# A change to a kernel

A Trainium2 kernel in raw Bass. Each change is traced through the code before it is run; then its result is given, and at the end why.

## The inputs

From the reference program:

~~~python
kernel_name = 'mk_hybrid_d1_jaxref_r8_3c020f'
~~~

The reference program's inputs, by name, type and shape:

~~~text
L0_attn_a_hidden_states: float32 [4, 512, 128]
L0_attn_a_rms1_w: float32 [128]
L0_attn_a_rms2_w: float32 [128]
L0_attn_a_in_proj_w: float32 [128, 512]
L0_attn_a_conv_w: float32 [256, 1, 4]
L0_attn_a_conv_b: float32 [256]
L0_attn_a_x_proj_w: float32 [256, 96]
L0_attn_a_dt_proj_w: float32 [64, 256]
L0_attn_a_dt_proj_b: float32 [256]
L0_attn_a_A_log: float32 [256, 16]
L0_attn_a_D_skip: float32 [256]
L0_attn_a_out_proj_w: float32 [256, 128]
L0_attn_a_router_w: float32 [128, 8]
L0_attn_a_Wg: float32 [8, 128, 512]
L0_attn_a_Wu: float32 [8, 128, 512]
L0_attn_a_Wd: float32 [8, 512, 128]
L0_attn_b_W_dq: float32 [64, 128]
L0_attn_b_W_uq: float32 [128, 64]
L0_attn_b_W_dkv: float32 [64, 128]
L0_attn_b_W_uk: float32 [128, 64]
L0_attn_b_W_uv: float32 [128, 64]
L0_attn_b_W_o: float32 [128, 128]
L0_ffn_w_gate: int32 [384, 128]
L0_ffn_w_up: int32 [384, 128]
L0_ffn_w_down: int32 [128, 384]
~~~

## The kernel

This version passes the check below. Parts that the changes do not touch are left out, as marked.

~~~python
from contextlib import ExitStack
import concourse.bass as bass
from concourse import mybir
F32 = mybir.dt.float32
BF16 = mybir.dt.bfloat16
I32 = mybir.dt.int32
U32 = mybir.dt.uint32
ALU = mybir.AluOpType
ACT = mybir.ActivationFunctionType
AX = mybir.AxisListType.X
P = 128
EPS = 1e-5
NEG = -1.0e38
class Chain:
    def __init__(self, eng, sem):
        self.eng, self.sem, self.n = eng, sem, 0
    def link(self, ins):
        self.n += 1
        ins.then_inc(self.sem, 1)
        self.eng.wait_ge(self.sem, self.n)
def build(nc, x_in, rms1_w, rms2_w, in_proj_w, conv_w, conv_b, x_proj_w, dt_proj_w, dt_proj_b,
          A_log, D_skip, out_proj_w, router_w, Wg, Wu, Wd, W_dq, W_uq, W_dkv, W_uk, W_uv, W_o,
          w_gate, w_up, w_down, out):
    NB, L, D = x_in.shape
    NT = NB * L // P
    TB = L // P
    DI = in_proj_w.shape[1] // 2
    CT = DI // P
    NS = A_log.shape[1]
# ... lines 30 to 36 left out
    NH, HS = 16, D // 16
    HG = 4
    HB = 2
    HL = HB * L
    QS = float(HS) ** -0.5
# ... lines 42 to 46 left out
    with ctx:
        def sb(name, shape, dt=F32):
            return ctx.enter_context(nc.sbuf_tensor(name, shape, dt))
        def sem(name):
            return ctx.enter_context(nc.semaphore(name))
        ps = ctx.enter_context(nc.psum_tensor("ps", [P, 8, 512], F32))
        def bank(k, n=1):
            return ps[:, k, :] if n == 1 else ps[:, k:k + n, :]
# ... lines 55 to 57 left out
        xT = sb("xT", [P, 2, L])
        stats = sb("stats", [P, NT, 6])
        mv = sb("mv", [P, NT, 2])
        small = sb("small", [P, 4, NT])
        ident = sb("ident", [P, P])
        cmask = sb("cmask", [P, L])
        identb = sb("identb", [P, P], BF16)
        kmask = sb("kmask", [P, P], BF16)
        neghalf = sb("neghalf", [P, NT])
        moew = sb("moew", [P, 2, 3, FF])
# ... lines 68 to 78 stand in the diff
        wtok = sb("wtok", [P, NT, NE])
        iota8 = sb("iota8", [P, NE])
        wqq = sb("wqq", [P, D])
        junk_r = sb("junk_r", [P, 2 * TB])
# ... lines 83 to 89 stand in the diff
            n = 1
            for s in shape:
                n *= s
            words = n if dt != BF16 else n // 2
            a = arena[:, at[0]:at[0] + words]
            at[0] += words
            assert at[0] <= ARENA, at[0]
            if dt != F32:
                a = a.bitcast(dt)
            names = " ".join(f"a{i}" for i in range(len(shape)))
            if len(shape) == 1:
                return a
            return a.rearrange(f"p ({names}) -> p {names}", **{f"a{i}": s for i, s in enumerate(shape)})
# ... lines 103 to 114 left out
        sel = carve([2 * NS, P], BF16)
# ... lines 116 to 124 left out
        bc3 = carve([HL], BF16)
# ... lines 126 to 131 left out
        at[0] = scan_from
        bs = carve([2, HL])
# ... lines 134 to 140 stand in the diff
        wflt = carve([3, HID])
        adq, auq, adkv, auk, auv, ao = (carve([P]) for _ in range(6))
# ... lines 143 to 145 left out
        hh = carve([2, FT, L])
        at[0] = 0
# ... lines 148 to 160 stand in the diff
        s_x = [sem(f"x_loaded{b}") for b in range(NB)]
        s_w = sem("mamba_weights_loaded")
# ... lines 163 to 171 left out
        s_wpc = sem("weight_prep_copied")
# ... lines 173 to 183 left out
        s_dts = sem("dt_ready")
        s_bc3 = sem("bc_split_ready")
# ... lines 186 to 191 stand in the diff
        s_dl = sem("delta_ready")
        s_dx = sem("dx_ready")
        s_bps = sem("b_broadcast_done")
        s_cps = sem("c_broadcast_done")
        s_bs = sem("b_copied")
# ... lines 197 to 199 left out
        s_hc = sem("hC_ready")
        s_ys = sem("y_summed")
# ... lines 202 to 226 left out
        s_fd = sem("ffn_down_done")
        s_fa = sem("ffn_added")
# ... lines 229 to 244 stand in the diff
        s_ot = sem("o_copied")
        s_ott = sem("o_transposed")
        s_ya = sem("attn_added")
        block = ctx.enter_context(nc.Block())
        def wait(eng, s, n):
            if not isinstance(n, int) or n > 0:
# ... lines 251 to 256 stand in the diff
                 (w2c[:, :], rms2_w.rearrange("(p o) -> p o", o=1)),
                 (ipw[:, :], in_proj_w), (dtw[0:RK, :], dt_proj_w), (rw[:, :], router_w),
# ... lines 259 to 261 left out
        for e in range(CT):
            rows = x_proj_w[e * P:e * P + P, :]
# ... lines 264 to 267 left out
        def turn(rows, cols=P):
# ... lines 269 to 272 left out
        for src, dst in ((0, wgT), (1, wuT), (2, None)):
# ... lines 274 to 278 left out
        prep += [(turn(QL), auq[:, 0:QL], ident[:], True, auqT[0:QL, :], 0),
                 (turn(P), ao[:, :], ident[:], True, aoT[:, :], 0),
                 (turn(P), adq[0:QL, :], auqT[0:QL, :], False, wqq[:], n0 + 1),
                 (turn(P), auqT[0:QL, :], adq[0:QL, :], False, aqqT[:, :], n0 + 1),
                 (turn(KVL), auk[:, 0:KVL], aqqT[:, :], False, akT[0:KVL, :], n0 + 4),
                 (turn(KVL), auv[:, 0:KVL], aoT[:, :], False, av[0:KVL, :], n0 + 2),
# ... lines 285 to 295 stand in the diff
            sp.sem_inc(s_acc, 2)
            for b in range(NB):
                sp.dma_start(x[:, tiles(b), :], xd[b]).then_inc(s_x[b], 16)
            for dst, src in (
# ... lines 300 to 304 left out
            ):
                sp.dma_start(dst, src).then_inc(s_aw, 16)
            with sp.Fori(0, NE // 2) as pair:
                e0 = pair * 2
                for k in range(2):
                    sp.wait_ge(s_dn, e0 * 4 + 4 * (k + 1))
                    e = e0 + k
                    for i, w in enumerate((Wg, Wu)):
                        sp.dma_start(moew[:, k, i, :],
# ... lines 314 to 319 stand in the diff
            sp.wait_ge(s_out, 16 * NB)
        @block.gpsimd
        def _(pool):
            G = nc.gpsimd
            ch = Chain(pool, s_pch)
            G.memset(ident[:], 0.0)
# ... lines 326 to 333 stand in the diff
            G.affine_select(out=cmask[:, L - P:L], in_=cmask[:, L - P:L], compare_op=ALU.is_ge, fill=NEG,
                            base=0, pattern=[[-1, P]], channel_multiplier=1)
            G.affine_select(out=kmask[:], in_=kmask[:], compare_op=ALU.is_ge, fill=NEG,
                            base=0, pattern=[[1, P]], channel_multiplier=-1)
            G.iota(iota8[:], pattern=[[1, NE]], base=0, channel_multiplier=0,
                   allow_small_or_imprecise_dtypes=True)
# ... lines 340 to 357 stand in the diff
                G.tensor_tensor(small[:, 2, col:col + width], small[:, src, col:col + width],
                                neghalf[:, col:col + width], ALU.pow).then_inc(s_rstd, 1)
            for h in range(HB):
                for c in range(HB):
                    b = HB * h + c
                    powers(5 * h + 2 * c + 1, TB * b, TB)
                    powers(5 * h + 2 * c + 2, TB * b, TB)
                for c in range(HB):
                    pool.wait_ge(s_dl, HB * h + c + 1)
                    G.tensor_tensor(dx[:, :, c * L:c * L + L], delta[:, :, c * L:c * L + L],
                                    xc[:, :, c * L:c * L + L], ALU.mult).then_inc(s_dx, 1)
                pool.wait_ge(s_dx, HB * h + HB)
                with pool.Fori(0, NS // 2) as pair:
                    n0 = pair * 2
                    for k in range(2):
                        n = n0 + (h * NS + k)
                        pool.wait_ge(s_bs, n + 1)
                        for e in range(CT):
                            pool.wait_ge(s_scan, 2 * n + e + 1)
# ... lines 377 to 385 stand in the diff
            ch = Chain(act, s_ach)
            for dst, src in loads:
                act.dma_start(dst, src).then_inc(s_w, 16)
            S.preload_act_table(ACT.Exp)
            act.wait_ge(s_w, 16 * len(loads))
            S.activation(aneg[:, :, :], aneg[:, :, :], ACT.Exp).then_inc(s_aexp, 1)
            act.wait_ge(s_aw, 16 * 9)
            S.copy(wflt[:, :, :], wint[:, :, :]).then_inc(s_wflt, 1)
            for h in range(HB):
                for c in range(HB):
                    b = HB * h + c
                    act.wait_ge(s_tr, b + 1)
                    S.activation(xT[:, c, :], bank(c), ACT.Copy, scale=w1c[:, 0:1]).then_inc(s_xT, 1)
                for c in range(HB):
                    b = HB * h + c
                    banks = ((2, 3, 4, 5), (6, 7, 0, 1))[c]
                    for e in range(CT):
                        act.wait_ge(s_ip, 4 * b + e + 1)
                        S.copy(xip[:, c, e, 4:4 + L], bank(banks[e])).then_inc(s_xi, 1)
                    for e in range(CT):
                        act.wait_ge(s_ip, 4 * b + 2 + e + 1)
                        S.activation(zs[:, e, c * L:c * L + L], bank(banks[2 + e]), ACT.Silu).then_inc(s_zs, 1)
                for c in range(HB):
                    b = HB * h + c
                    for e in range(CT):
                        act.wait_ge(s_cv, 2 * b + e + 1)
                        S.activation(xc[:, e, c * L:c * L + L], bank((2, 6)[c] + e), ACT.Silu,
                                     bias=convb[:, e:e + 1]).then_inc(s_xc, 1)
# ... lines 414 to 442 left out
                S.activation(small_r(h), small_r(h), ACT.Exp).then_inc(s_re, 1)
            act.wait_ge(s_wt, HB)
            S.preload_act_table(ACT.Silu)
            with act.Fori(0, NE // 2) as pair:
                e0 = pair * 2
                for j in range(2 * NB):
                    for f in range(FT):
# ... lines 450 to 452 left out
                        S.activation(sg[:, f % 2, :], bank(f % 2), ACT.Silu).then_inc(s_sg, 1)
            def ffn(p):
                for b in range(NB):
                    q = p * NB + b
                    act.wait_ge(s_ft, q + 1)
                    S.copy(xT[:, b % 2, :], bank(6 + b % 2)).then_inc(s_fxT, 1)
                    for f in range(HT):
                        m = q * HT + f
                        act.wait_ge(s_fg, m + 1)
                        wait(act, s_fh, m - 1)
                        S.activation(fsg[:, m % 2, :], bank(m % 2), ACT.Silu, scale=DQ).then_inc(s_fs, 1)
            ffn(0)
# ... lines 465 to 504 stand in the diff
            V = nc.vector
            ch = Chain(dve, s_dch)
            count = {"var": 0}
            def moments(src, b, n=TB):
                t0 = TB * b
                for j in range(n):
                    last = V.bn_stats(stats[:, t0 + j, :], src[:, t0 + j, :])
# ... lines 512 to 515 left out
            def power(n):
                count["var"] += 1
                n.then_inc(s_var, 1)
                dve.wait_ge(s_rstd, count["var"])
# ... lines 520 to 527 left out
            V.tensor_copy(identb[:], ident[:])
            V.tensor_copy(sel[:, :, :], selr[:, :].unsqueeze(2).to_broadcast([P, 2 * NS, P]))
            for e in range(CT):
                for k in range(DC):
                    V.tensor_scalar(convd[:, e, k, :], ident[:], convw[:, e, k:k + 1], None, ALU.mult)
                last = V.tensor_scalar(dskd[:, e, :], ident[:], dsk[:, e:e + 1], None, ALU.mult)
            last.then_inc(s_dconst, 1)
            for n, (src, _, _, _, dst, _) in enumerate(prep):
                dve.wait_ge(s_wp, n + 1)
                if n == NPREP - 2:
# ... lines 538 to 549 stand in the diff
                    sl = slice(TB * b, TB * b + TB)
                    dve.wait_ge(s_x[b], 16)
                    moments(x, b)
                    power(V.tensor_scalar(small[:, 1, sl], mv[:, sl, 1], EPS, None, ALU.add))
# ... lines 554 to 566 left out
                for c in range(HB):
                    b = HB * h + c
                    cs = slice(c * L, c * L + L)
                    src = ps[0:96, (5, 1)[c], :]
# ... lines 571 to 577 left out
                for c in range(HB):
# ... lines 579 to 583 left out
                    V.scalar_tensor_tensor(u[:, c, :, :], v[:, c, :, :], -1.0, v[:, c, :, :],
                                           ALU.mult, ALU.min).then_inc(s_v, 1)
                for c in range(HB):
                    b = HB * h + c
                    dve.wait_ge(s_u, b + 1)
                    V.scalar_tensor_tensor(delta[:, :, c * L:c * L + L], v[:, c, :, :], 0.0, u[:, c, :, :],
                                           ALU.max, ALU.add).then_inc(s_dl, 1)
# ... lines 591 to 594 left out
                with dve.Fori(0, NS // 2) as pair:
                    n0 = pair * 2
                    for k in range(2):
                        n = n0 + (h * NS + k)
                        for e in range(CT):
                            dve.wait_ge(s_da, 2 * n + e + 1)
                            dve.wait_ge(s_dbx, 2 * n + e + 5)
                            dve.wait_ge(s_hc, 2 * n + e + 1)
                            V.tensor_tensor_scan(hst[:, e, :], dA[:, k, e, :], dBx[:, k, e, :], 0.0,
                                                 ALU.mult, ALU.add).then_inc(s_scan, 1)
                        dve.wait_ge(s_cps, n + 1)
# ... lines 606 to 616 stand in the diff
                    b = HB * h + c
                    dve.wait_ge(s_op, b + 1)
                    V.tensor_tensor(r[:, tiles(b), :], bank(4 + c).rearrange("p (j d) -> p j d", j=TB),
                                    r[:, tiles(b), :], ALU.add).then_inc(s_r, 1)
                dve.wait_ge(s_r, HB * h + HB)
                sl = slice(2 * TB * h, 2 * TB * h + 2 * TB)
# ... lines 623 to 637 left out
                V.tensor_tensor(sc, lg, m8.unsqueeze(2).to_broadcast([P, NTH, NE]), ALU.subtract).then_inc(s_rx, 1)
# ... lines 639 to 655 left out
            with dve.Fori(0, NE // 2) as pair:
# ... lines 657 to 664 left out
                def add(j):
# ... lines 666 to 680 left out
            def layernorm(b, k, done):
                sl = slice(TB * b, TB * b + TB)
# ... lines 683 to 688 left out
            def ffn(p):
                def head(b):
                    if p == 0:
                        ch.link(V.tensor_tensor(x[:, tiles(b), :], x[:, tiles(b), :], r[:, tiles(b), :], ALU.add))
                    else:
                        dve.wait_ge(s_ya, TB * (b + 1))
                    wait(dve, s_ft, p * NB + b - 1)
                    layernorm(b, b % 2, s_fn)
                def hid(b, f):
# ... lines 698 to 700 left out
                    if f == 0:
                        wait(dve, s_fd, p * NB + b - 1)
                    V.tensor_tensor(fhh[:, b % 2, f, :], fsg[:, m % 2, :], bank(2 + m % 2), ALU.mult).then_inc(s_fh, 1)
                def add(b):
                    q = p * NB + b
                    dve.wait_ge(s_fd, q + 1)
                    V.scalar_tensor_tensor(x[:, tiles(b), :], bank(4 + b % 2).rearrange("p (j d) -> p j d", j=TB),
                                           DQ * DQ, x[:, tiles(b), :], ALU.mult, ALU.add).then_inc(s_fa, 1)
                head(0)
                for b in range(NB):
                    if b + 1 < NB:
                        head(b + 1)
                    for f in range(HT):
                        hid(b, f)
                        if f == 1 and b:
                            add(b - 1)
# ... lines 717 to 766 stand in the diff
            T = nc.tensor
            def mm(o, l, rr, start=True, stop=True):
                return T.matmul(o, l, rr, start=start, stop=stop)
            pe.wait_ge(s_const, 2)
            pe.wait_ge(s_wflt, 1)
            pe.wait_ge(s_aw, 16 * 9)
# ... lines 773 to 779 stand in the diff
                    pe.wait_ge(s_rx, h)
                for c in range(HB):
                    b = HB * h + c
                    pe.wait_ge(s_nb, b + 1)
                    for j in range(TB):
                        last = T.transpose(ps[:, c, j * P:j * P + P], nb[:, c, j, :], ident[:])
                    last.then_inc(s_tr, 1)
                pe.wait_ge(s_xT, HB * h + HB)
                for c in range(HB):
                    banks = ((2, 3, 4, 5), (6, 7, 0, 1))[c]
                    for m in range(4):
                        mm(bank(banks[m]), ipw[:, m * P:m * P + P], xT[:, c, :]).then_inc(s_ip, 1)
# ... lines 792 to 812 left out
                for c in range(HB):
                    b = HB * h + c
                    pe.wait_ge(s_dts, b + 1)
                    for e in range(CT):
                        mm(bank((2, 6)[c] + e), dtw[0:RK, e * P:e * P + P], dts[0:RK, c, :]).then_inc(s_dtp, 1)
                pe.wait_ge(s_v, HB * h + HB)
                pe.wait_ge(s_bc3, HB * h + HB)
# ... lines 820 to 853 stand in the diff
                        for e in range(CT):
                            last = mm(ps[:, 4 + c, j * P:j * P + P], zs[:, e, c * L + j * P:c * L + j * P + P],
# ... lines 856 to 897 left out
            def ffn(p):
# ... lines 899 to 905 left out
                def gate_up(b, f):
                    m = (p * NB + b) * HT + f
                    wait(pe, s_fh, m - 1)
                    mm(bank(m % 2), wgT[:, f * P:f * P + P], xT[:, b % 2, :]).then_inc(s_fg, 1)
                    mm(bank(2 + m % 2), wuT[:, f * P:f * P + P], xT[:, b % 2, :]).then_inc(s_fu, 1)
                def down(b):
                    q = p * NB + b
                    pe.wait_ge(s_fh, q * HT + HT)
                    wait(pe, s_fa, q - 1)
# ... lines 915 to 927 left out
                            down(b - 1)
# ... lines 929 to 1017 stand in the diff
_INS = ["L0_attn_a_" + n for n in _INS] + ["L0_attn_b_" + n for n in
# ... lines 1019 to 1021 left out
def kernel(**inputs):
# ... lines 1023 to 1027 left out
    arrays, args = {}, []
    for name in _INS:
        a = _np.ascontiguousarray(inputs[name])
        arrays[f"in_{name}"] = a
        args.append(nc.dram_tensor(f"in_{name}", a.shape, _mybir.dt.from_np(a.dtype), kind="ExternalInput").ap())
# ... lines 1033 to 1036 left out
~~~

## The check

Each version is built for the chip and then run in the instruction-level simulator with its race detector on. The run must end, and the outputs must be finite and agree with the reference within bounds. A version can fail by a data race, a semaphore race, a deadlock, NaN or inf, wrong values, a read of memory that it has not written, or a refusal by the build. The simulator fills memory that was never written with NaN and refuses most reads of bytes that still belong to an earlier tile.

## Change 1, to the kernel above

~~~diff
--- before.py
+++ after.py
@@ -68,11 +68,8 @@
         wgT = sb("wgT", [P, HID])
         wuT = sb("wuT", [P, HID])
         wdT = sb("wdT", [P, HT, D])
-        wqm = sb("wqm", [P, HG, D])
         mT = sb("mT", [P, D])
         vx = sb("vx", [P, D])
-        hmask = sb("hmask", [P, HG])
-        hone = sb("hone", [P, HG])
         w1c = sb("w1c", [P, 1])
         w2c = sb("w2c", [P, 1])
         rw = sb("rw", [P, NE])
@@ -83,7 +80,7 @@
         rmax = sb("rmax", [P, 2 * TB, 8])
         ridx = sb("ridx", [P, 2 * TB, 8], U32)
         req = sb("req", [P, 2, 2 * TB, NE])
-        ARENA = 35 * 1024
+        ARENA = 38 * 1024
         arena = sb("arena", [P, ARENA])
         at = [0]
         def carve(shape, dt=F32):
@@ -134,7 +131,7 @@
         dA = carve([2, CT, HL])
         dBx = carve([2, CT, HL])
         hst = carve([CT, HL])
-        hC = carve([CT, HL])
+        hC = carve([2, CT, HL])
         assert v_to <= at[0]
         at[0] = scan_from
         wint = carve([3, HID], I32)
@@ -148,13 +145,20 @@
         fsg = carve([2, L])
         fhh = carve([2, HT, L])
         at[0] = 0
-        qm = carve([HG, L])
-        qa = carve([2, HG, L])
-        km = carve([2, HG, L])
-        vv = carve([2, TB, NH, 32])
-        pt = carve([2, HG, L])
-        ot = carve([HG, L])
-        zm = carve([TB, HG, P])
+        QR = 7 * HS
+        MR = QR + 3
+        qq = carve([NB, NH // 2, L], BF16)
+        kk = carve([NB, NH // 2, L], BF16)
+        vv = carve([NB, TB, NH, 32])
+        pt = carve([2, 4, L])
+        ot = carve([4, L])
+        qp = carve([2, 3, L], BF16)
+        qr = carve([2, L])
+        nm = carve([2, TB, NH])
+        nr = carve([2, TB, NH])
+        m3 = carve([2, TB, 3, NH], BF16)
+        mrow = carve([2, L], BF16)
+        onesr = carve([NH // 2, L], BF16)
         junk = carve([2, L])
         rs = carve([TB, NH])
         yn = carve([TB, D])
@@ -186,6 +190,8 @@
         s_dtp = sem("dt_proj_done")
         s_v = sem("softplus_input_ready")
         s_aexp = sem("exp_A_ready")
+        s_ones = sem("ones_placed")
+        s_vv1 = sem("values_cleared")
         s_vv0 = sem("attn_buffers_cleared")
         s_rs = sem("reciprocal_sum_ready")
         s_u = sem("softplus_log_ready")
@@ -229,16 +235,19 @@
         s_an = sem("attn_normalised")
         s_at = sem("attn_transposed")
         s_axT = sem("attn_xT_ready")
-        s_aq = sem("attn_q_done")
-        s_ak = sem("attn_k_done")
+        s_aq = sem("attn_qk_done")
         s_av = sem("attn_v_done")
-        s_qm = sem("q_masked")
-        s_km = sem("k_masked")
+        s_qh = sem("first_part_ready")
+        s_qr = sem("rest_ready")
+        s_qp = sem("parts_ready")
+        s_qk = [sem(f"qk_rows_placed{b}") for b in range(NB)]
         s_vv = sem("v_ready")
         s_s1 = sem("scores_q_major")
         s_mx = sem("row_max_ready")
-        s_zq = sem("q_with_max_done")
-        s_qa = sem("q_with_max_ready")
+        s_m3 = sem("max_parts_ready")
+        s_mt = sem("max_transposed")
+        s_mr = sem("max_rows_ready")
+        s_mp = [sem(f"max_rows_placed{b}") for b in range(NB)]
         s_s2 = sem("scores_k_major")
         s_ex = sem("exp_done")
         s_pv = sem("pv_done")
@@ -251,6 +260,7 @@
                 eng.wait_ge(s, n)
         def tiles(b):
             return slice(TB * b, TB * b + TB)
+        max_rows = bank(7).bitcast(BF16)[0:3 * NH, 0:L]
         def small_r(h):
             return wtok[:, 2 * TB * h:2 * TB * h + 2 * TB, :]
         loads = [(w1c[:, :], rms1_w.rearrange("(p o) -> p o", o=1)),
@@ -285,11 +295,30 @@
                  (turn(P), adkv[0:KVL, :], akT[0:KVL, :], False, mT[:], n0 + 5),
                  (turn(P), adkv[0:KVL, :], av[0:KVL, :], False, vx[:], n0 + 6)]
         NPREP = len(prep)
+        PAIRS, UNITS, LAG = NH // 2, (NH // 4) * TB, 2
+        steps = [("project", 0), ("project", 1)]
+        for a in range(NB * PAIRS + PAIRS + LAG):
+            b, j = divmod(a, PAIRS)
+            if b < NB:
+                steps.append(("maxima", b, j))
+                if j == PAIRS - 1:
+                    steps.append(("place_max", b))
+                if j == 3 and b + 2 < NB:
+                    steps.append(("project", b + 2))
+            for c in (2 * (a - PAIRS - LAG), 2 * (a - PAIRS - LAG) + 1):
+                if 0 <= c < NB * UNITS:
+                    steps.append(("unit", c))
+                    if c % UNITS == UNITS - 1:
+                        steps.append(("finish", c // UNITS))
+        def attend(**parts):
+            for name, *args in steps:
+                if name in parts:
+                    parts[name](*args)
         @block.sync
         def _(sp):
             sp.sem_inc(s_dbx, 4)
             sp.sem_inc(s_scan, 4)
-            sp.sem_inc(s_ys, 2)
+            sp.sem_inc(s_ys, 4)
             sp.sem_inc(s_hc, 2)
             sp.sem_inc(s_hm, 2)
             sp.sem_inc(s_dn, 8)
@@ -314,6 +343,24 @@
                                      w[bass.ds(e, 1), :, :].rearrange("e p f -> (e p) f")).then_inc(s_mw[k], 16)
                     sp.dma_start(moew[:, k, 2, :].rearrange("p (t d) -> p t d", t=FT),
                                  Wd[bass.ds(e, 1), :, :].rearrange("e (t p) d -> p (e t) d", p=P)).then_inc(s_mw[k], 16)
+            sp.wait_ge(s_vv0, 2)
+            for b in range(NB):
+                for r in range(2):
+                    sp.dma_start(kk[64 * r + QR:64 * r + MR, b, :, :], onesr[0:3, :, :]).then_inc(s_ones, 16)
+            def project(b):
+                for w, (dst, parts) in enumerate(((qq, (0, 0, 1, 0, 2, 1, 1)), (kk, (0, 1, 0, 2, 0, 1, 2)))):
+                    sp.wait_ge(s_qp, 2 * (2 * b + w) + 2)
+                    for n, part in enumerate(parts):
+                        src = qp[:, w, part, :].rearrange("(j r d) t -> r d j t", r=2, d=HS)
+                        for r in range(2):
+                            sp.dma_start(dst[64 * r + HS * n:64 * r + HS * n + HS, b, :, :],
+                                         src[r]).then_inc(s_qk[b], 16)
+            def place_max(b):
+                sp.wait_ge(s_mr, b + 1)
+                src = mrow[0:3 * NH, b % 2, :].rearrange("(c j r) t -> r c j t", c=3, r=2)
+                for r in range(2):
+                    sp.dma_start(qq[64 * r + QR:64 * r + MR, b, :, :], src[r]).then_inc(s_mp[b], 16)
+            attend(project=project, place_max=place_max)
             for b in range(NB):
                 sp.wait_ge(s_fa, NB + b + 1)
                 sp.dma_start(od[b], x[:, tiles(b), :]).then_inc(s_out, 16)
@@ -326,8 +373,6 @@
             G.memset(selr[:, :], 0.0)
             G.memset(cmask[:], 0.0)
             G.memset(kmask[:], 0.0)
-            G.memset(hmask[:], 0.0)
-            G.memset(hone[:], 0.0)
             ch.link(G.memset(neghalf[:], -0.5))
             G.affine_select(out=ident[:], in_=ident[:], compare_op=ALU.not_equal, fill=1.0, base=0,
                             pattern=[[-1, P]], channel_multiplier=1).then_inc(s_const, 1)
@@ -340,18 +385,6 @@
             for q in range(3):
                 ch.link(G.affine_select(out=selr[:, :], in_=selr[:, :], compare_op=ALU.not_equal, fill=1.0,
                                         base=-2 * NS * q, pattern=[[-1, 2 * NS]], channel_multiplier=1))
-            for g in range(4):
-                sl = slice(32 * g, 32 * g + 32)
-                ch.link(G.memset(hmask[sl, :], 1.0))
-                ch.link(G.affine_select(out=hmask[sl, :], in_=hmask[sl, :], compare_op=ALU.is_ge, fill=0.0,
-                                        base=0, pattern=[[-HS, HG]], channel_multiplier=1))
-                ch.link(G.affine_select(out=hmask[sl, :], in_=hmask[sl, :], compare_op=ALU.is_ge, fill=0.0,
-                                        base=HS - 1, pattern=[[HS, HG]], channel_multiplier=-1))
-                ch.link(G.affine_select(out=hone[sl, 0:HG - 1], in_=hone[sl, 0:HG - 1], compare_op=ALU.not_equal,
-                                        fill=1.0, base=-HS, pattern=[[-HS, HG - 1]], channel_multiplier=1))
-                ch.link(G.affine_select(out=hone[sl, HG - 1:HG], in_=hone[sl, HG - 1:HG],
-                                        compare_op=ALU.not_equal, fill=1.0, base=0,
-                                        pattern=[[-HS, 1]], channel_multiplier=1))
             pool.sem_inc(s_const, 1)
             def powers(n, col, width, src=1):
                 pool.wait_ge(s_var, n)
@@ -377,9 +410,31 @@
                             G.tensor_tensor(dBx[:, k, e, :], dx[:, e, :], bs[:, k, :],
                                             ALU.mult).then_inc(s_dbx, 1)
                 powers(5 * h + 5, 2 * TB * h, 2 * TB)
-            for p in range(3):
+            def ffn_powers(p):
                 for b in range(NB):
                     powers(5 * HB + NB * p + b + 1, TB * b, TB)
+            ffn_powers(0)
+            def project(b):
+                powers(5 * HB + NB + b + 1, TB * b, TB)
+                for w in range(2):
+                    n = 2 * b + w
+                    pool.wait_ge(s_qr, n + 1)
+                    if b:
+                        pool.wait_ge(s_qk[b - 1], 16 * 14 * (w + 1))
+                    G.tensor_copy(qp[:, w, 1, :], qr[:, w, :]).then_inc(s_qp, 1)
+                    pool.wait_ge(s_qp, 2 * n + 1)
+                    G.tensor_tensor(qp[:, w, 2, :], qr[:, w, :], qp[:, w, 1, :], ALU.subtract).then_inc(s_qp, 1)
+            def place_max(b):
+                k = b % 2
+                pool.wait_ge(s_mx, (b + 1) * NH * TB)
+                wait(pool, s_mt, b - 1)
+                ch.link(G.tensor_copy(m3[:, k, :, 0, :], nm[:, k, :, :]))
+                ch.link(G.tensor_tensor(nr[:, k, :, :], nm[:, k, :, :], m3[:, k, :, 0, :], ALU.subtract))
+                ch.link(G.tensor_copy(m3[:, k, :, 1, :], nr[:, k, :, :]))
+                G.tensor_tensor(m3[:, k, :, 2, :], nr[:, k, :, :], m3[:, k, :, 1, :],
+                                ALU.subtract).then_inc(s_m3, 1)
+            attend(project=project, place_max=place_max)
+            ffn_powers(2)
         @block.scalar
         def _(act):
             S = nc.scalar
@@ -465,40 +520,33 @@
             def project(b):
                 act.wait_ge(s_at, b + 1)
                 S.copy(xT[:, b % 2, :], bank(7)).then_inc(s_axT, 1)
-                act.wait_ge(s_aq, b + 1)
-                for i in range(HG):
-                    S.activation(qm[:, i, :], bank(7), ACT.Copy, scale=hmask[:, i:i + 1]).then_inc(s_qm, 1)
-                act.wait_ge(s_ak, b + 1)
-                for i in range(HG):
-                    S.activation(km[:, b % 2, i, :], bank(7), ACT.Identity, scale=hmask[:, i:i + 1],
-                                 bias=hone[:, i:i + 1]).then_inc(s_km, 1)
+                for w in range(2):
+                    act.wait_ge(s_aq, 2 * b + w + 1)
+                    if b:
+                        act.wait_ge(s_qk[b - 1], 16 * 14 * (w + 1))
+                    S.copy(qp[:, w, 0, :], bank(7)).then_inc(s_qh, 1)
                 act.wait_ge(s_av, b + 1)
-                S.copy(vv[:, b % 2, :, :, 0:HS], bank(7).rearrange("p (t h d) -> p t h d", t=TB, d=HS)).then_inc(s_vv, 1)
-            def with_max(b):
-                for i in range(HG):
-                    act.wait_ge(s_zq, HG * b + i + 1)
-                    S.copy(qa[:, b % 2, i, :], bank(7)).then_inc(s_qa, 1)
-            def exps(b, i):
-                for kt in range(TB):
-                    m = (b * HG + i) * TB + kt
-                    if m >= 2:
-                        act.wait_ge(s_pv, m - 1)
-                    for g in range(4):
-                        act.wait_ge(s_s2, 4 * m + g + 1)
-                        S.activation(pt[:, kt % 2, g, kt * P:L], ps[:, g, kt * P:L], ACT.Exp).then_inc(s_ex, 1)
-                act.wait_ge(s_pv, (b * HG + i + 1) * TB)
-                wait(act, s_ott, b * TB if i == 0 else 0)
-                S.copy(ot[:, i, :], bank(6)).then_inc(s_ot, 1)
+                S.copy(vv[:, b, :, :, 0:HS], bank(7).rearrange("p (t h d) -> p t h d", t=TB, d=HS)).then_inc(s_vv, 1)
+            def place_max(b):
+                act.wait_ge(s_mt, b + 1)
+                if b >= 2:
+                    act.wait_ge(s_mp[b - 2], 32)
+                S.copy(mrow[0:3 * NH, b % 2, :], max_rows).then_inc(s_mr, 1)
+            def unit(c):
+                kt = c % TB
+                wait(act, s_pv, c - 1)
+                for q in range(2):
+                    act.wait_ge(s_s2, 2 * c + q + 1)
+                    S.activation(pt[:, c % 2, 2 * q:2 * q + 2, kt * P:L], ps[:, 2 * q:2 * q + 2, kt * P:L],
+                                 ACT.Exp).then_inc(s_ex, 1)
+                if kt == TB - 1:
+                    b, n = c // UNITS, c // TB
+                    act.wait_ge(s_pv, c + 1)
+                    wait(act, s_ott, b * TB)
+                    S.copy(ot[:, n % 4, :], bank(6)).then_inc(s_ot, 1)
             act.wait_ge(s_fa, NB)
-            project(0)
-            with_max(0)
-            for b in range(NB):
-                if b + 1 < NB:
-                    project(b + 1)
-                for i in range(HG):
-                    exps(b, i)
-                if b + 1 < NB:
-                    with_max(b + 1)
+            act.wait_ge(s_vv0, 2)
+            attend(project=project, place_max=place_max, unit=unit)
             ffn(1)
         @block.vector
         def _(dve):
@@ -538,12 +586,6 @@
                     V.tensor_scalar(dst, src, QS, None, ALU.mult).then_inc(s_wpc, 1)
                 else:
                     V.tensor_copy(dst, src).then_inc(s_wpc, 1)
-            V.memset(wqm[:, :, :], 0.0).then_inc(s_wpc, 1)
-            dve.wait_ge(s_wpc, NPREP + 1)
-            for i in range(HG):
-                V.tensor_copy(wqm[:, i, :].rearrange("p (g w) -> p g w", w=32)[:, :, HS * i:HS * i + HS],
-                              wqq[:].rearrange("p (g w) -> p g w", w=32)[:, :, HS * i:HS * i + HS]
-                              ).then_inc(s_wpc, 1)
             for h in range(HB):
                 for c in range(HB):
                     b = HB * h + c
@@ -606,11 +648,11 @@
                         for e in range(CT):
                             dve.wait_ge(s_scan, 2 * n + e + 5)
                             dve.wait_ge(s_ys, 2 * n + e + 1)
-                            V.tensor_tensor(hC[:, e, :].rearrange("p (c l) -> p c l", c=HB),
+                            V.tensor_tensor(hC[:, k, e, :].rearrange("p (c l) -> p c l", c=HB),
                                             hst[:, e, :].rearrange("p (c l) -> p c l", c=HB),
                                             bank(4, 2), ALU.mult).then_inc(s_hc, 1)
                 for e in range(CT):
-                    dve.wait_ge(s_ys, 2 * NS * (h + 1) + e + 1)
+                    dve.wait_ge(s_ys, 2 * NS * (h + 1) + e + 3)
                     V.tensor_tensor(zs[:, e, :].rearrange("p (c l) -> p c l", c=HB), bank(2 * e, 2),
                                     zs[:, e, :].rearrange("p (c l) -> p c l", c=HB), ALU.mult).then_inc(s_yg, 1)
                 for c in range(HB):
@@ -717,50 +759,41 @@
                 add(NB - 1)
             ffn(0)
             dve.wait_ge(s_fa, NB)
-            V.memset(vv[:, :, :, :, :], 0.0)
-            ch.link(V.memset(zm[:, :, :, :], 0.0))
-            for k in range(2):
-                last = V.memset(vv[:, k, :, :, HS:HS + 1], 1.0)
-            last.then_inc(s_vv0, 1)
-            def norm(b):
+            last = V.memset(vv[:, :, :, :, :].rearrange("p b t h w -> p (b t h) w"), 0.0)
+            V.memset(onesr[:, :, :], 1.0).then_inc(s_vv0, 1)
+            last.then_inc(s_vv1, 1)
+            dve.wait_ge(s_vv1, 1)
+            V.memset(vv[:, :, :, :, :].rearrange("p b t h w -> p (b t h) w")[:, :, HS:HS + 1], 1.0).then_inc(s_vv0, 1)
+            def project(b):
                 wait(dve, s_at, b - 1)
                 layernorm(b, b % 2, s_an)
-            def maxima(b, i):
+                for w in range(2):
+                    dve.wait_ge(s_qh, 2 * b + w + 1)
+                    wait(dve, s_qp, 2 * (2 * b + w - 2) + 2)
+                    V.tensor_tensor(qr[:, w, :], bank(7), qp[:, w, 0, :], ALU.subtract).then_inc(s_qr, 1)
+            def maxima(b, j):
                 for qt in range(TB):
-                    for g in range(4):
-                        m = ((b * HG + i) * TB + qt) * 4 + g
-                        w = (qt + 1) * P
+                    w = (qt + 1) * P
+                    for r in range(2):
+                        m = ((b * PAIRS + j) * TB + qt) * 2 + r
                         dve.wait_ge(s_s1, m + 1)
-                        if b and i == 0 and qt == 0 and g == 0:
-                            dve.wait_ge(s_zq, HG * b)
-                        col = 32 * g + HS * ((i + 1) % HG)
+                        if b >= 2 and m % (2 * PAIRS * TB) == 0:
+                            dve.wait_ge(s_m3, b - 1)
                         wait(dve, s_mx, m - 1)
-                        V.tensor_tensor_reduce(out=junk[:, m % 2, 0:w], in0=ps[:, 4 + m % 2, 0:w], in1=cmask[:, L - w:L],
-                                               scale=-1.0, scalar=3.0e38, op0=ALU.add, op1=ALU.min,
-                                               accum_out=zm[:, qt, i, col:col + 1]).then_inc(s_mx, 1)
+                        V.tensor_tensor_reduce(out=junk[:, m % 2, 0:w], in0=ps[:, 4 + m % 2, 0:w],
+                                               in1=cmask[:, L - w:L], scale=-1.0, scalar=3.0e38,
+                                               op0=ALU.add, op1=ALU.min,
+                                               accum_out=nm[:, b % 2, qt, 2 * j + r:2 * j + r + 1]).then_inc(s_mx, 1)
             def finish(b):
                 for qt in range(TB):
                     dve.wait_ge(s_ott, b * TB + qt + 1)
-                    o4 = bank(7).rearrange("p (i g w) -> p i g w", i=HG, g=4)
-                    V.reciprocal(rs[:, qt, :].rearrange("p (i g) -> p i g", i=HG), o4[:, :, :, HS]).then_inc(s_rs, 1)
+                    o = bank(7).rearrange("p (h w) -> p h w", w=32)
+                    V.reciprocal(rs[:, qt, :], o[:, :, HS]).then_inc(s_rs, 1)
                     dve.wait_ge(s_rs, b * TB + qt + 1)
-                    yv = yn[:, qt, :].rearrange("p (g i d) -> p i g d", g=4, i=HG)
-                    for i in range(HG):
-                        last = V.tensor_tensor(
-                            yv[:, i, :, :], o4[:, i, :, 0:HS],
-                            rs[:, qt, HG * i:HG * i + HG].unsqueeze(2).to_broadcast([P, 4, HS]), ALU.mult)
-                    ch.link(last)
+                    ch.link(V.tensor_tensor(yn[:, qt, :].rearrange("p (h d) -> p h d", d=HS), o[:, :, 0:HS],
+                                            rs[:, qt, :].unsqueeze(2).to_broadcast([P, NH, HS]), ALU.mult))
                     V.tensor_tensor(x[:, TB * b + qt, :], x[:, TB * b + qt, :], yn[:, qt, :], ALU.add).then_inc(s_ya, 1)
-            norm(0)
-            for i in range(HG):
-                maxima(0, i)
-            for b in range(NB):
-                if b + 1 < NB:
-                    norm(b + 1)
-                for i in range(HG):
-                    if b + 1 < NB:
-                        maxima(b + 1, i)
-                finish(b)
+            attend(project=project, maxima=maxima, finish=finish)
             ffn(1)
         @block.tensor
         def _(pe):
@@ -773,7 +806,7 @@
             for n, (o, l, rr, turned, _, need) in enumerate(prep):
                 wait(pe, s_wpc, max(need, n - 7))
                 (T.transpose(o, l, rr) if turned else mm(o, l, rr)).then_inc(s_wp, 1)
-            pe.wait_ge(s_wpc, NPREP + 1 + HG)
+            pe.wait_ge(s_wpc, NPREP)
             pe.wait_ge(s_dconst, 1)
             for h in range(HB):
                 if h:
@@ -820,34 +853,35 @@
                 for e in range(CT):
                     for c in range(HB):
                         mm(bank(2 * e + c), dskd[:, e, :], xc[:, e, c * L:c * L + L], stop=False)
-                def broadcast(bk, row, done):
+                def ysum(k, e, stop):
                     for c in range(HB):
-                        last = mm(bank(bk + c), sel[0:96, row, :], bc3[0:96, c * L:c * L + L])
-                    last.then_inc(done, 1)
-                def ysum(e, stop):
-                    for c in range(HB):
-                        last = mm(bank(2 * e + c), ident[:], hC[:, e, c * L:c * L + L], start=False, stop=stop)
+                        last = mm(bank(2 * e + c), ident[:], hC[:, k, e, c * L:c * L + L], start=False, stop=stop)
                     last.then_inc(s_ys, 1)
-                broadcast(6, 0, s_bps)
-                broadcast(4, NS, s_cps)
-                with pe.Fori(1, NS, 1) as n:
+                def row(n):
+                    return sel[0:96, bass.ds(n, 1), :].rearrange("p o q -> p (o q)")
+                def state(n, k):
                     gn = n + h * NS
                     pe.wait_ge(s_bs, gn)
                     for c in range(HB):
-                        last = mm(bank(6 + c), sel[0:96, bass.ds(n, 1), :].rearrange("p o q -> p (o q)"),
-                                  bc3[0:96, c * L:c * L + L])
+                        last = mm(bank(6 + c), row(n), bc3[0:96, c * L:c * L + L])
                     last.then_inc(s_bps, 1)
-                    pe.wait_ge(s_hc, 2 * gn + 1)
-                    ysum(0, False)
                     pe.wait_ge(s_hc, 2 * gn + 2)
                     for c in range(HB):
-                        last = mm(bank(4 + c), sel[0:96, bass.ds(n + NS, 1), :].rearrange("p o q -> p (o q)"),
-                                  bc3[0:96, c * L:c * L + L])
+                        last = mm(bank(4 + c), row(n + NS), bc3[0:96, c * L:c * L + L])
                     last.then_inc(s_cps, 1)
-                    ysum(1, False)
+                    for e in range(CT):
+                        ysum(1 - k, e, False)
+                for bk, r0, done in ((6, 0, s_bps), (4, NS, s_cps)):
+                    for c in range(HB):
+                        last = mm(bank(bk + c), sel[0:96, r0, :], bc3[0:96, c * L:c * L + L])
+                    last.then_inc(done, 1)
+                state(1, 1)
+                with pe.Fori(1, NS // 2) as pair:
+                    for k in range(2):
+                        state(pair * 2 + k, k)
+                pe.wait_ge(s_hc, 2 * NS * (h + 1) + 2)
                 for e in range(CT):
-                    pe.wait_ge(s_hc, 2 * NS * (h + 1) + 1 + e)
-                    ysum(e, True)
+                    ysum(1, e, True)
                 pe.wait_ge(s_yg, 2 * h + 2)
                 for c in range(HB):
                     for j in range(TB):
@@ -929,89 +963,80 @@
                 down(NB - 1)
             ffn(0)
             pe.wait_ge(s_fa, NB)
+            bank7_read = [None]
+            def bank7(reader, count):
+                if bank7_read[0]:
+                    for s, n in bank7_read[0]:
+                        pe.wait_ge(s, n)
+                bank7_read[0] = list(zip(reader, count))
             def project(b):
                 pe.wait_ge(s_an, b + 1)
-                wait(pe, s_qa, HG * b)
-                wait(pe, s_ya, TB * (b - 1))
+                bank7((s_axT,), (b + 1,))
                 for j in range(TB):
                     last = T.transpose(ps[:, 7, j * P:j * P + P], nb[:, b % 2, j, :], ident[:])
                 last.then_inc(s_at, 1)
-                pe.wait_ge(s_axT, b + 1)
-                mm(bank(7), wqq[:], xT[:, b % 2, :]).then_inc(s_aq, 1)
-                pe.wait_ge(s_qm, HG * b + HG)
-                mm(bank(7), mT[:], xT[:, b % 2, :]).then_inc(s_ak, 1)
-                pe.wait_ge(s_km, HG * b + HG)
+                for w, weight in enumerate((wqq, mT)):
+                    bank7((s_qh, s_qr), (2 * b + w + 1,) * 2)
+                    mm(bank(7), weight[:], xT[:, b % 2, :]).then_inc(s_aq, 1)
+                bank7((s_vv,), (b + 1,))
                 for j in range(TB):
                     last = mm(ps[:, 7, j * P:j * P + P], xT[:, b % 2, j * P:j * P + P], vx[:])
                 last.then_inc(s_av, 1)
-            def query_major(b, i):
+            def maxima(b, j):
+                if j == 0:
+                    pe.wait_ge(s_qk[b], 16 * 28)
                 for qt in range(TB):
-                    for g in range(4):
-                        m = ((b * HG + i) * TB + qt) * 4 + g
-                        gs = slice(32 * g, 32 * g + 32)
+                    for r in range(2):
+                        m = ((b * PAIRS + j) * TB + qt) * 2 + r
+                        rows = slice(64 * r, 64 * r + QR)
                         wait(pe, s_mx, m - 1)
-                        mm(ps[:, 4 + m % 2, 0:(qt + 1) * P], qm[gs, i, qt * P:qt * P + P],
-                           km[gs, b % 2, i, 0:(qt + 1) * P]).then_inc(s_s1, 1)
-            def with_max(b):
-                pe.wait_ge(s_mx, (b + 1) * HG * TB * 4)
-                pe.wait_ge(s_vv, b + 1)
-                for i in range(HG):
-                    wait(pe, s_qa, HG * b + i)
-                    mm(bank(7), wqm[:, i, :], xT[:, b % 2, :], stop=False)
-                    for qt in range(TB):
-                        last = mm(ps[:, 7, qt * P:qt * P + P], zm[:, qt, i, :], ident[:], start=False,
-                                  stop=(qt == TB - 1))
-                    last.then_inc(s_zq, 1)
-            def key_major(b, i):
-                def scores(kt):
-                    m = (b * HG + i) * TB + kt
-                    for g in range(4):
-                        gs = slice(32 * g, 32 * g + 32)
-                        wait(pe, s_ex, 4 * (m - 1) + g + 1)
-                        mm(ps[:, g, kt * P:L], km[gs, b % 2, i, kt * P:kt * P + P],
-                           qa[gs, b % 2, i, kt * P:L], stop=False)
-                    for g in range(4):
-                        mm(ps[:, g, kt * P:kt * P + P], identb[:], kmask[:], start=False).then_inc(s_s2, 1)
-                def values(kt):
-                    m = (b * HG + i) * TB + kt
-                    pe.wait_ge(s_ex, 4 * (m + 1))
-                    if kt == 0:
-                        wait(pe, s_ot, b * HG + i)
-                    for g in range(4):
-                        last = mm(ps[32 * g:32 * g + 32, 6, kt * P:L], vv[:, b % 2, kt, HG * g + i, :],
-                                  pt[:, kt % 2, g, kt * P:L], start=(kt == 0), stop=(kt == TB - 1))
-                    last.then_inc(s_pv, 1)
-                scores(0)
-                for kt in range(TB):
-                    if kt + 1 < TB:
-                        scores(kt + 1)
-                    values(kt)
+                        mm(ps[:, 4 + m % 2, 0:(qt + 1) * P], qq[rows, b, j, qt * P:qt * P + P],
+                           kk[rows, b, j, 0:(qt + 1) * P]).then_inc(s_s1, 1)
+            def place_max(b):
+                pe.wait_ge(s_m3, b + 1)
+                bank7((s_mr,), (b + 1,))
+                for qt in range(TB):
+                    last = T.transpose(max_rows[:, qt * P:qt * P + P],
+                                       m3[:, b % 2, qt, :, :].rearrange("p c h -> p (c h)"), identb[:])
+                last.then_inc(s_mt, 1)
+            def scores(c):
+                b, u, kt = c // UNITS, c // TB % 4, c % TB
+                if c % UNITS == 0:
+                    pe.wait_ge(s_mp[b], 32)
+                for q in range(2):
+                    wait(pe, s_ex, 2 * (c - 1) + q + 1)
+                    for r in range(2):
+                        rows = slice(64 * r, 64 * r + MR)
+                        mm(ps[:, 2 * q + r, kt * P:L], kk[rows, b, 2 * u + q, kt * P:kt * P + P],
+                           qq[rows, b, 2 * u + q, kt * P:L], stop=False)
+                    for r in range(2):
+                        last = mm(ps[:, 2 * q + r, kt * P:kt * P + P], identb[:], kmask[:], start=False)
+                    last.then_inc(s_s2, 1)
+            def values(c):
+                b, u, kt = c // UNITS, c // TB % 4, c % TB
+                pe.wait_ge(s_ex, 2 * c + 2)
+                if kt == 0:
+                    wait(pe, s_ot, c // TB)
+                for g in range(4):
+                    last = mm(ps[32 * g:32 * g + 32, 6, kt * P:L], vv[:, b, kt, 4 * u + g, :],
+                              pt[:, c % 2, g, kt * P:L], start=(kt == 0), stop=(kt == TB - 1))
+                last.then_inc(s_pv, 1)
+            def unit(c):
+                if c % UNITS == 0:
+                    scores(c)
+                if c % UNITS != UNITS - 1:
+                    scores(c + 1)
+                values(c)
             def finish(b):
-                pe.wait_ge(s_ot, HG * (b + 1))
+                pe.wait_ge(s_ot, 4 * (b + 1))
                 for qt in range(TB):
-                    wait(pe, s_ya, b * TB + qt)
-                    if qt == 0:
-                        wait(pe, s_vv, min(b + 2, NB))
-                    for i in range(HG):
-                        last = T.transpose(ps[:, 7, i * P:i * P + P], ot[:, i, qt * P:qt * P + P], ident[:])
+                    bank7((s_ya,), (b * TB + qt + 1,))
+                    for u in range(4):
+                        last = T.transpose(ps[:, 7, u * P:u * P + P], ot[:, u, qt * P:qt * P + P], ident[:])
                     last.then_inc(s_ott, 1)
-            pe.wait_ge(s_vv0, 1)
-            project(0)
-            for i in range(HG):
-                query_major(0, i)
-            with_max(0)
-            for b in range(NB):
-                if b + 1 < NB:
-                    project(b + 1)
-                pe.wait_ge(s_qa, HG * (b + 1))
-                for i in range(HG):
-                    if b + 1 < NB:
-                        query_major(b + 1, i)
-                    key_major(b, i)
-                finish(b)
-                if b + 1 < NB:
-                    pe.wait_ge(s_ya, TB * (b + 1))
-                    with_max(b + 1)
+            pe.wait_ge(s_vv0, 2)
+            pe.wait_ge(s_ones, 16 * 2 * NB)
+            attend(project=project, maxima=maxima, place_max=place_max, unit=unit, finish=finish)
             ffn(1)
 _INS = ["hidden_states", "rms1_w", "rms2_w", "in_proj_w", "conv_w", "conv_b", "x_proj_w", "dt_proj_w",
         "dt_proj_b", "A_log", "D_skip", "out_proj_w", "router_w", "Wg", "Wu", "Wd"]
~~~

### Trace

1. Hunks in order.
 - Drops `wqm`, `hmask`, `hone`; `ARENA` goes 35 to 38 KiB-words.
 - `hC` gains a slot dimension.
 - Attention buffers are recarved (`qq`, `kk`, `vv`, `qp`, `qr`, `nm`, `nr`, `m3`, `mrow`, `onesr`).
 - New semaphores `s_ones`, `s_vv1`, `s_qh`, `s_qr`, `s_qp`, `s_qk[b]`, `s_m3`, `s_mt`, `s_mr`, `s_mp[b]`; a view `max_rows` of bank 7; a shared `steps` list.
 - SP gains attention DMAs, and `s_ys` starts at 4. GpSimd loses the mask builders and gains splits into bf16 parts.
 - ScalarE, VectorE and TensorE attention are rewritten around `attend`.
 - TensorE's state loop is unrolled by two, and its `s_wpc` wait becomes `NPREP`.

2. Arena. Bank copies into `xT` give L=512 and TB=4; D=128 and NH=16 give HS=8. With NB=4 the words are: `qq` 8192, `kk` 8192, `vv` 8192, `pt` 4096, `ot` 2048, `qp` 1536, `qr` 1024, `nm`+`nr` 256, `m3` 192, `mrow` 512, `onesr` 2048, `junk` 1024, `rs` 64, `yn` 512. The sum is 37888, under 38912. The scan layout grows by one `hC` slot, 2048 words, against 3072 added. The total of SBUF cannot be formed from the printed lines.

3. Is the `hC` slot safe? VectorE waits `s_ys >= 2n+e+1` before `hC[:, k, e, :]`. With start 4, that needs the sum of state n-2 for e: 4+2(n-2)+e+1 = 2n+e+1. For n=0 and e=1 the need is 2, already met. TensorE's `state(1,1)` waits `s_hc >= 2*gn+2`, both products of state 0, then overwrites banks 4 and 5 and runs `ysum(0, e)`. The loop covers n=2..15; the tail sums slot 1 after `2*NS*(h+1)+2`. VectorE's last wait `2*NS*(h+1)+e+3` is exactly 4+2*NS*(h+1)-2+e+1. The counts agree.

4. Do head and row indices agree? Head is 2j+r in `nm`; unit u with bank 2q+r gives 4u+2q+r, the same head, and `vv[:, b, kt, 4*u+g, :]` uses g=2q+r. `kk` rows 64r+0..55 come from seven 8-row pieces and 56..58 from `onesr`; `qq` rows 56..58 come from `mrow`. `maxima` reads 56 rows and `scores` 59. Every row read has a writer, and TensorE waits `s_qk[b] >= 448`, `s_ones` in full and `s_mp[b] >= 32`.

5. Can the step order deadlock? `project(2)` stands at a=3 and `place_max(0)` at a=7 on every engine that has them; unit 0 starts at a=10. GpSimd's `place_max(0)` needs 64 maxima, all issued by a=7. `scores(c+1)` is withheld at c%16==15, so it never needs later maxima. The last step gives c=16*NB-1. No cycle appears.

6. Bank 7 and the small buffers. Each `bank7` call waits for the previous readers: `s_axT`, then `s_qh` with `s_qr`, then `s_vv`, `s_mr` or `s_ya`. VectorE reads bank 7 only after ScalarE's `s_qh`, so the two reads do not collide. `nm` reuse waits `s_m3 >= b-1`, `m3` reuse waits `s_mt >= b-1`, and `mrow` reuse waits the full 32 of `s_mp[b-2]`. `qr` reuse waits `s_qp`, for b=1 w=0 at 2. `max_rows` is bf16 with bf16 input, which a transpose writes uncast. These close.

7. Does clearing precede use? Both memsets that raise `s_vv0` are needed for 2, and SP, ScalarE and TensorE wait for 2. `vv` column HS is written after `s_vv1`, and ScalarE fills only 0:HS. This closes.

8. Do the DMA sources address what they mean? `qp[:, w, part, :].rearrange("(j r d) t -> r d j t")` leaves a non-leading j stepping 16 partitions, and `mrow`'s j steps 2. The Trainium skill's page on DMA warns that an SBUF-side pattern stepping partitions in a later dimension builds but mis-addresses on the chip. Whether the simulator follows the flat reading is not settled by the code, so this remains a second suspicion.

9. Does the reuse of `qp` wait for the right DMAs? SP in `project(b)` issues 14 DMAs from `qp[:, 0]` after `s_qp >= 4b+2`, then 14 from `qp[:, 1]` after `s_qp >= 4b+4`, all `.then_inc(s_qk[b], 16)`. Between the groups SP waits for nothing on `s_qk`. For b=1, w=0, ScalarE does `act.wait_ge(s_qk[b - 1], 16 * 14 * (w + 1))`, that is `s_qk[0] >= 224`, then overwrites `qp[:, 0, 0, :]`. GpSimd uses the same threshold for parts 1 and 2.

10. Can 224 be reached otherwise? The w=1 group of b=0 needs only `s_qp >= 4`, which depends on bank 7 and on `qr[:, 1, :]`, not on the w=0 DMAs landing. Both groups can therefore be in flight, 448 possible increments. The Trainium skill's DMA page says completion is not FIFO per issuing engine, and that two in-flight DMAs sharing a semaphore let a partial count pass early. So 224 may mix w=0 and w=1 increments while a w=0 DMA still reads `qp[:, 0]`.

11. Does another wait cover it? TensorE's full wait of 448 on `s_qk[0]` stands in `maxima(0, 0)`, after `project(0)` and `project(1)` in `steps`, so it does not precede ScalarE's b=1 write. The w=1 wait is 448 and complete. The w=0 partial threshold stays open for b=1, and for b=2 on `s_qk[1]`. In contrast, the other printed DMA waits in the change take a full count: `s_mp[b]` 32, `s_ones` 16*2*NB.

12. Weighing. The scan, step order, banks and indices hold. The partial wait on `s_qk` can be met by different increments on any schedule where the two groups overlap, and it is met at the second projection. The SBUF patterns of step 8 are less certain in the simulator. The forecast is a semaphore race on `s_qk[0]`, with some chance that the same SP queue is taken as ordered and the version passes.

Verdict before the run: it fails with a semaphore race (chance of passing: 36 in 100).

### Result

The version was refused by the build.

~~~text
AssertionError: Cannot rearrange SBTensorHandle or PSumTensorHandle across different partitions
  line 317, in build: @block.sync
  line 363, in _: attend(project=project, place_max=place_max)
  line 316, in attend: parts[name](*args)
  line 354, in project: src = qp[:, w, part, :].rearrange("(j r d) t -> r d j t", r=2, d=HS)
~~~

## Trying a fix

Step 8's suspicion is the fault: line 354 splits partitions of `qp` with `"(j r d) t -> r d j t"`, and the build refuses it. `mrow` repeats the slip. Repair needs one partition run per head; full waits on separate `s_qk` semaphores also close step 9's gap.

~~~diff
--- before.py
+++ after.py
@@ -157,5 +157,5 @@
         nm = carve([2, TB, NH])
         nr = carve([2, TB, NH])
-        m3 = carve([2, TB, 3, NH], BF16)
+        m3 = carve([2, TB, NH, 3], BF16)
         mrow = carve([2, L], BF16)
         onesr = carve([NH // 2, L], BF16)
@@ -241,5 +241,5 @@
         s_qr = sem("rest_ready")
         s_qp = sem("parts_ready")
-        s_qk = [sem(f"qk_rows_placed{b}") for b in range(NB)]
+        s_qk = [[sem(f"qk_rows_placed{b}_{w}") for w in range(2)] for b in range(NB)]
         s_vv = sem("v_ready")
         s_s1 = sem("scores_q_major")
@@ -352,13 +352,14 @@
                     sp.wait_ge(s_qp, 2 * (2 * b + w) + 2)
                     for n, part in enumerate(parts):
-                        src = qp[:, w, part, :].rearrange("(j r d) t -> r d j t", r=2, d=HS)
-                        for r in range(2):
-                            sp.dma_start(dst[64 * r + HS * n:64 * r + HS * n + HS, b, :, :],
-                                         src[r]).then_inc(s_qk[b], 16)
+                        for hd in range(NH):
+                            j, r = divmod(hd, 2)
+                            sp.dma_start(dst[64 * r + HS * n:64 * r + HS * n + HS, b, j, :],
+                                         qp[HS * hd:HS * hd + HS, w, part, :]).then_inc(s_qk[b][w], 16)
             def place_max(b):
                 sp.wait_ge(s_mr, b + 1)
-                src = mrow[0:3 * NH, b % 2, :].rearrange("(c j r) t -> r c j t", c=3, r=2)
-                for r in range(2):
-                    sp.dma_start(qq[64 * r + QR:64 * r + MR, b, :, :], src[r]).then_inc(s_mp[b], 16)
+                for hd in range(NH):
+                    j, r = divmod(hd, 2)
+                    sp.dma_start(qq[64 * r + QR:64 * r + MR, b, j, :],
+                                 mrow[3 * hd:3 * hd + 3, b % 2, :]).then_inc(s_mp[b], 16)
             attend(project=project, place_max=place_max)
             for b in range(NB):
@@ -421,5 +422,5 @@
                     pool.wait_ge(s_qr, n + 1)
                     if b:
-                        pool.wait_ge(s_qk[b - 1], 16 * 14 * (w + 1))
+                        pool.wait_ge(s_qk[b - 1][w], 16 * 7 * NH)
                     G.tensor_copy(qp[:, w, 1, :], qr[:, w, :]).then_inc(s_qp, 1)
                     pool.wait_ge(s_qp, 2 * n + 1)
@@ -429,8 +430,8 @@
                 pool.wait_ge(s_mx, (b + 1) * NH * TB)
                 wait(pool, s_mt, b - 1)
-                ch.link(G.tensor_copy(m3[:, k, :, 0, :], nm[:, k, :, :]))
-                ch.link(G.tensor_tensor(nr[:, k, :, :], nm[:, k, :, :], m3[:, k, :, 0, :], ALU.subtract))
-                ch.link(G.tensor_copy(m3[:, k, :, 1, :], nr[:, k, :, :]))
-                G.tensor_tensor(m3[:, k, :, 2, :], nr[:, k, :, :], m3[:, k, :, 1, :],
+                ch.link(G.tensor_copy(m3[:, k, :, :, 0], nm[:, k, :, :]))
+                ch.link(G.tensor_tensor(nr[:, k, :, :], nm[:, k, :, :], m3[:, k, :, :, 0], ALU.subtract))
+                ch.link(G.tensor_copy(m3[:, k, :, :, 1], nr[:, k, :, :]))
+                G.tensor_tensor(m3[:, k, :, :, 2], nr[:, k, :, :], m3[:, k, :, :, 1],
                                 ALU.subtract).then_inc(s_m3, 1)
             attend(project=project, place_max=place_max)
@@ -524,5 +525,5 @@
                     act.wait_ge(s_aq, 2 * b + w + 1)
                     if b:
-                        act.wait_ge(s_qk[b - 1], 16 * 14 * (w + 1))
+                        act.wait_ge(s_qk[b - 1][w], 16 * 7 * NH)
                     S.copy(qp[:, w, 0, :], bank(7)).then_inc(s_qh, 1)
                 act.wait_ge(s_av, b + 1)
@@ -531,5 +532,5 @@
                 act.wait_ge(s_mt, b + 1)
                 if b >= 2:
-                    act.wait_ge(s_mp[b - 2], 32)
+                    act.wait_ge(s_mp[b - 2], 16 * NH)
                 S.copy(mrow[0:3 * NH, b % 2, :], max_rows).then_inc(s_mr, 1)
             def unit(c):
@@ -985,5 +986,6 @@
             def maxima(b, j):
                 if j == 0:
-                    pe.wait_ge(s_qk[b], 16 * 28)
+                    for w in range(2):
+                        pe.wait_ge(s_qk[b][w], 16 * 7 * NH)
                 for qt in range(TB):
                     for r in range(2):
@@ -998,10 +1000,10 @@
                 for qt in range(TB):
                     last = T.transpose(max_rows[:, qt * P:qt * P + P],
-                                       m3[:, b % 2, qt, :, :].rearrange("p c h -> p (c h)"), identb[:])
+                                       m3[:, b % 2, qt, :, :].rearrange("p h c -> p (h c)"), identb[:])
                 last.then_inc(s_mt, 1)
             def scores(c):
                 b, u, kt = c // UNITS, c // TB % 4, c % TB
                 if c % UNITS == 0:
-                    pe.wait_ge(s_mp[b], 32)
+                    pe.wait_ge(s_mp[b], 16 * NH)
                 for q in range(2):
                     wait(pe, s_ex, 2 * (c - 1) + q + 1)
~~~

Each DMA now copies 8 or 3 consecutive partitions for one head, so no rearrange crosses partitions. With `m3` ordered head then part, transposed row 3h+c is the row meant. Every `s_qk` wait takes its full 1792 and `s_mp` its full 256. Risks are the 112 DMAs per projection, the larger semaphore values, four more semaphores, and faults in the attention code that the build never reached. A pass is somewhat more likely than not. Chance of passing: 62 in 100.

The patched version passed the check.

The pass confirms that slices of whole partition runs build and that the attention code agrees with the reference; the patched version was not run on a chip. The patch cures the fault for the check. It gives up the wide copies: 28 DMAs per batch become 224, which is 112 for each w and not for the whole of `project(b)`, and 2 for the maxima become 16. One partition run per head is one repair, not the only one: the regrouping could also be done on a DRAM-side view. The separate `s_qk` semaphores were not tested alone, so no run shows the need for them.

## Why change 1 failed

The rule is the builder's own, given by its message: a `rearrange` of an SBUF or PSUM handle may not go across partitions. Line 354 splits the partition axis and moves a piece of it into a later place. Before the change, attention fed no DMA from SBUF; masks and matmuls selected the heads in place, so no such view was asked for.

On a chip. The build refuses this version, so no program exists and nothing reaches a chip.

The trace in hindsight. Step 8 found the right lines but took the wrong consequence. It quoted the `qp` view and named the `mrow` one, then relied on the Trainium skill's DMA page, that such a pattern builds and mis-addresses, and left the matter to the simulator. Here the pattern was to be made with `rearrange`, and the builder refuses that call. Step 12 then ranked it below the semaphore finding, although a refusal comes before any run.

Steps 9 and 10 describe a possible second fault that no run reached. The w=1 increments are ordered neither after the wait for 224 nor after the w=0 increments that it means to count, so by the rule for such waits they race with it. The patched version gives each w its own semaphore and waits for its full count.

To carry over. When a change to a raw Bass kernel adds a `rearrange` on an SBUF or PSUM slice, for a DMA or any other use, check whether its first axis, the partitions, is split and reordered; for such handles this builder refuses that before anything runs.
